# A change to a kernel

A Trainium2 kernel in raw Bass. Each change is traced through the code before it is run; then its result is given, and at the end why.

## The inputs

From the reference program:

~~~python
kernel_name = 'mk_conv_preact_d1_conv_nchw256_294fd3'
_drawn_inputs = setup_inputs
def setup_inputs(seed: int = 0):
    np.random.seed(seed)
    _w = jnp.asarray
    def _rec_inputs():
        import jax
        import jax.numpy as jnp
        _gk = jax.random.key(seed)
        x = -0.000125 + 0.9999 * jax.random.normal(jax.random.fold_in(_gk, 1), (32, 256, 64, 64), jnp.float32)
        return x
    x = _rec_inputs()
    def _L0_conv_setup():
        import jax, jax.numpy as jnp
        import numpy as np
        K = 3
        key = jax.random.key(seed)
        k1, k2 = jax.random.split(key)
        B, CIN, COUT, L = (32, 256, 256, 64)
        x = jax.random.normal(k1, (B, CIN, L, L), dtype=jnp.float32)
        rng = jnp.sqrt(jnp.asarray(1.0 / (CIN * K * K), dtype=jnp.float32))
        weight = (jax.random.uniform(k2, (COUT, CIN, K, K), dtype=jnp.float32) - 0.5) * 2.0 * rng
        return {'x': x, 'weight': weight}
    _L0_conv_all = _L0_conv_setup()
    _L0_conv_in = {k: v for k, v in _L0_conv_all.items() if k in ('weight', )}
    del _L0_conv_all
    return {
        "x": x,
        "L0_conv_weight": _L0_conv_in["weight"],
    }
def setup_inputs(seed=0):
    import zlib
    import numpy as np
    out = dict(_drawn_inputs(seed))
    spreads = {}
    factors = {}
    for name, (base, spread) in spreads.items():
        noise = np.random.default_rng([zlib.crc32(name.encode()), seed]).standard_normal(out[name].shape)
        drawn = base * np.exp(spread * noise) if base else spread * noise
        out[name] = jnp.asarray(drawn.astype(out[name].dtype))
    for name, factor in factors.items():
        out[name] = (out[name] * factor).astype(out[name].dtype)
    return out
~~~

## The kernel

This version passes the check below. Parts that the changes do not touch are left out, as marked.

~~~python
import concourse.bass as bass
from concourse import mybir
from contextlib import ExitStack
def groupnorm_conv3x3_residual(nc: bass.Bass, x: bass.AP, weight: bass.AP, out: bass.AP):
    f32, f16, i32 = mybir.dt.float32, mybir.dt.float16, mybir.dt.int32
    ALU = mybir.AluOpType
    ACT = mybir.ActivationFunctionType
    AX = mybir.AxisListType
    IMAGES, C, H, W = x.shape
    P = 128
    CH = C // P
    GROUP = C // 32
    HALF = H // 2
    TILES = HALF // 4
    CT = CH * TILES
    HW2 = W // 2
    NPIX = TILES * W
    NCOL = TILES * HW2
    PIECE = HALF * W
    KW = 3
    UCOL = KW * CH * C
    TAP = CH * C
    GN_EPS = 1e-5
    ROW_SCALE = 32.0
    TAP_SCALE = 2.0 ** 14
    TAP_PART = 24.0
    LAST = IMAGES - 1
    A, B, E0, E5 = range(4)
    PAIR_BANKS = (((0, 1), (2, 3)), ((4, 5), (0, 1)))
    END_BANKS = ((2, 3), (4, 5))
    x_v = x.rearrange("n (c p) (h r) w -> n h c p (r w)", p=P, h=2)
    out_v = out.rearrange("n (c p) (h r) w -> n h c p (r w)", p=P, h=2)
    w_v = weight.rearrange("(c p) i a b -> c p (i a b)", p=P)
    with ExitStack() as ctx:
        def sb(name, shape, dt):
            return ctx.enter_context(nc.sbuf_tensor(name, shape, dt))
        def sem(name):
            return ctx.enter_context(nc.semaphore(name))
# ... lines 39 to 44 left out
        u_hi = sb("u_hi", [P, 4, UCOL], f16)
        u_lo = sb("u_lo", [P, 4, UCOL], f16)
        ue_hi = sb("ue_hi", [P, 2, 4, TAP], f16)
        ue_lo = sb("ue_lo", [P, 2, 4, TAP], f16)
        first = sb("first", [P, CH, 2, NPIX], f32)
        extra = sb("extra", [P, 2, NPIX], f32)
        sumdiff = sb("sumdiff", [P, CH, TILES, 2, W], f32)
# ... lines 52 to 64 left out
        wpow = sb("wpow", [P, CH], f32)
        expmask = sb("expmask", [P, CH], i32)
        wrec = sb("wrec", [P, CH], f32)
        unsc = sb("unsc", [P, 7, CH], f32)
        UNSC = (-4.0, 4.0, 1.0, 2.0, -2.0, 6.0, -6.0)
        FROM_A, MINUS_A, FROM_B, TWICE_B, MINUS_TWICE_B, FROM_E, MINUS_E = range(7)
        wT = [v_hi[:, E0:E5 + 1, :].rearrange("p k n -> p (k n)").bitcast(f32)[:, 0:UCOL],
              sumdiff[:, :, :, :, :].rearrange("p c t b w -> p (c t b w)")[:, 0:UCOL],
              first[:, :, :, :].rearrange("p c b n -> p (c b n)")[:, 0:UCOL]]
# ... lines 74 to 78 left out
        tmix = wbuf[:, 0:4 * TAP].rearrange("p (l k n) -> p l k n", l=2, k=2)
        middle = wbuf[:, 2 * UCOL:2 * UCOL + 2 * TAP].rearrange("p (l n) -> p l n", l=2)
        prod = ctx.enter_context(nc.psum_tensor("prod", [P, 8, NPIX], f32))
# ... lines 82 to 94 left out
        tmixed = sem("tmixed")
# ... lines 96 to 99 left out
        u_added = [sem(f"u_added{k}") for k in range(2)]
        outer_added = [sem(f"outer_added{l}") for l in range(2)]
        inner_added = [sem(f"inner_added{l}") for l in range(2)]
# ... lines 103 to 124 left out
        lo_made = sem("lo_made")
        lo_added = [sem(f"lo_added{k}") for k in range(4)]
        first_done = sem("first_done")
        pair_done = sem("pair_done")
        first_ready = sem("first_ready")
        pair_read = sem("pair_read")
        rows_added = sem("rows_added")
        fours_added = sem("fours_added")
        inner_done = sem("inner_done")
        inner_kept = sem("inner_kept")
        end_done = sem("end_done")
        end_read = sem("end_read")
        kept_added = sem("kept_added")
        x_done = sem("x_done")
        def wait_all(eng, *needs):
            needs = [(s, n) for s, n in needs if not isinstance(n, int) or n > 0]
            for s, n in needs:
                if not isinstance(n, int):
                    eng.lower_val(n)
            for s, n in needs:
                eng.wait_ge(s, n)
        def fine_ready(u, k):
            if k == A:
                return (lo_made, CH) if isinstance(u, int) and u == 0 else (lo_added[A], 16 * u)
            return (lo_added[k], 16 * u + 16)
        def kept(c):
            return first[:, 0] if c == 0 else extra
        block = ctx.enter_context(nc.Block())
        @block.sync
        def _(sp):
            def load(i, par, h, c):
                sp.dma_start(xbuf[:, par, h, c, :], x_v[i, h, c]).then_inc(x_loaded[h][c], 16)
            def image(i, par, more):
                for h in range(2):
                    for c in range(CH):
                        sp.wait_ge(x_done, 4 * i + 2 * h + c + 1)
                        sp.dma_start(out_v[i, h, c], xbuf[:, par, h, c, :]).then_inc(stored[h][c], 16)
                    for c in range(CH if more else 0):
                        wait_all(sp, (stored[h][c], 16 * i + 16), (x_loaded[h][c], 16 * i + 32))
                        load(i + 2, par, h, c)
            for c in range(CH):
                sp.dma_start(wraw[c], w_v[c]).then_inc(w_loaded[c], 16)
            for c in range(CH):
                for h in range(2):
                    load(0, 0, h, c)
            for h in range(2):
                if h == 1:
                    for l in range(2):
                        sp.wait_ge(inner_added[l], 16)
                for c in range(CH):
                    sp.wait_ge(x_loaded[h][c], 16)
                    load(1, 1, h, c)
            with sp.Fori(0, IMAGES // 2 - 1) as two:
                image(2 * two, 0, True)
                image(2 * two + 1, 1, True)
            image(LAST - 1, 0, False)
            image(LAST, 1, False)
            for h in range(2):
                for c in range(CH):
                    sp.wait_ge(stored[h][c], 16 * IMAGES)
        @block.gpsimd
        def _(pool):
            pool.memset(ident[:, :], 0.0).then_inc(const_step, 1)
            pool.memset(zrow[:, :, :], 0.0)
            edges = diff[:, :, :, :, :].rearrange("p c t r w -> p (c t r) w")
            pool.memset(edges[:, :, 0:1], 0.0)
            pool.memset(edges[:, :, W + 1:W + 2], 0.0)
            pool.memset(sums[:, :], 0.0)
            pool.memset(squares[:, :], 0.0)
            pool.wait_ge(const_step, 1)
            pool.affine_select(out=ident[:, :], in_=ident[:, :], compare_op=ALU.not_equal, fill=1.0,
                               base=0, pattern=[[-1, P]], channel_multiplier=1).then_inc(const_ready, 1)
            def add_weights(n, dst, src, done):
                pool.wait_ge(u_minus, n)
                pool.dma_start(dst, src, accum_op=ALU.add).then_inc(done, 16)
            def add_item(n):
                pool.wait_ge(nhi_ready, n)
                pool.dma_start(v_lo[:, item_kind(n), :], item[:, n % 2, :],
                               accum_op=ALU.add).then_inc(lo_added[item_kind(n)], 16)
            for k in range(2):
                add_weights(k + 1, u_lo[:, 2 + k, :], fours[k], u_added[k])
            for l in range(2):
                add_weights(3 + l, ue_lo[:, l, 0:2, :],
                            wT[2 * l].rearrange("p (b n) -> p b n", b=KW)[:, 0:3:2, :], outer_added[l])
            add_item(1)
            add_item(2)
            for l in range(2):
                add_weights(5 + l, ue_lo[:, l, 2:4, :], tmix[:, l], inner_added[l])
            for n in range(3, 8 * IMAGES):
                pool.wait_ge(nhi_ready, n)
                pool.dma_start(v_lo[:, item_kind(n), :], item[:, n % 2, :],
                               accum_op=ALU.add).then_inc(lo_added[item_kind(n)], 16)
        @block.scalar
        def _(act):
            def add_up(i, par, h, c):
                before = 2 * c + h if isinstance(i, int) and i == 0 else 4 * i + 2 * h + c
                wait_all(act, (x_loaded[h][c], 16 * (i + 1)), (squares_ready, CH * i), (sums_ready, before))
                nc.scalar.activation(xbuf[:, par, h, c, :], xbuf[:, par, h, c, :], ACT.Copy,
                                     accum_out=sums[:, CH * h + c:CH * h + c + 1]).then_inc(sums_ready, 1)
            def square_up(i, par, c):
                wait_all(act, (negmean_ready, i + 1), (squares_ready, CH * i + c), (diff_ready, 2 * i))
                nc.scalar.activation(xn[:, :, 1:HALF + 1, :].rearrange("p c r w -> p c (r w)"),
                                     xbuf[:, par, :, c, :], ACT.Square, bias=negmean[:, c:c + 1],
                                     accum_out=squares[:, c:c + 1]).then_inc(squares_ready, 1)
            def root_up(i):
                act.wait_ge(variance_ready, i + 1)
                nc.scalar.activation(gn[:, 1, :], gn[:, 0, :], ACT.Sqrt).then_inc(root_ready, 1)
            def norm_edges(i, h):
                wait_all(act, (diff_ready, 2 * i + h), (gain_ready, i + 1 if h == 0 else 0))
                if h == 1:
                    nc.scalar.activation(xn[:, :, 0, :], xn[:, :, HALF, :], ACT.Copy).then_inc(edge_copied, 1)
                    act.wait_ge(edge_copied, i + 1)
                nc.scalar.activation(xn[:, :, 0 if h == 0 else HALF + 1, :], zrow[:, :, :], ACT.Copy)
            def norm_rows(i, par, h, c):
                ins = nc.scalar.activation(xn[:, c, 1:HALF + 1, :].rearrange("p r w -> p (r w)"),
                                           xbuf[:, par, h, c, :], ACT.Identity,
                                           bias=shift[:, c:c + 1], scale=gain[:, c:c + 1])
                if h == 0:
                    ins = nc.scalar.activation(xn[:, c, HALF + 1, :], xbuf[:, par, 1, c, 0:W], ACT.Identity,
                                               bias=shift[:, c:c + 1], scale=gain[:, c:c + 1])
                ins.then_inc(norm_ready, 1)
            def normalise(i, par, h):
                norm_edges(i, h)
                norm_rows(i, par, h, 0)
                norm_rows(i, par, h, 1)
            def minus_high(u, k):
                n = 4 * u + k
                free = (pair_done, 4 * u + 2 * k - 2) if k < E0 else (end_done, 4 * u)
                wait_all(act, (rows_ready, n + 1), free)
                nc.scalar.activation(v_lo[:, k, :], item[:, k % 2, :], ACT.Copy,
                                     scale=-1.0).then_inc(nhi_ready, 1)
            def high(u, k):
                nc.scalar.activation(v_hi[:, k, :], item[:, k % 2, :], ACT.Copy).then_inc(hi_ready, 1)
            def copy_first(u, k, c):
                bank = prod[:, PAIR_BANKS[k][c][0], :]
                slot = ((x_done, 2 * u - 1) if c == 0 else (pair_read, 4 * u)) if k == A else \
                    (pair_read, 4 * u + c + 1)
                wait_all(act, (first_done, 4 * u + 2 * k + c + 1), slot)
                ins = nc.scalar.activation(first[:, c, 0, :], bank, ACT.Copy,
                                           scale=unsc[:, FROM_A if k == A else FROM_B, c:c + 1])
                if k == B:
                    ins = nc.scalar.activation(first[:, c, 1, :], bank, ACT.Copy,
                                               scale=unsc[:, TWICE_B, c:c + 1])
                ins.then_inc(first_ready, 1)
            def keep_inner(u, c):
                b0 = END_BANKS[c][0]
                m = prod[:, b0:b0 + 2, :].rearrange("p j (s n) -> p j s n", s=2)
                f = kept(c)[:, :, :].rearrange("p j (s n) -> p j s n", s=2)
                wait_all(act, (inner_done, 2 * u + c + 1),
                         (pair_read, 4 * u + 3) if c == 0 else (x_done, 2 * u))
                nc.scalar.activation(f[:, :, 0, :], m[:, :, 1, :], ACT.Copy, scale=unsc[:, MINUS_E, c:c + 1])
                nc.scalar.activation(f[:, :, 1, :], m[:, :, 0, :], ACT.Copy,
                                     scale=unsc[:, FROM_E, c:c + 1]).then_inc(inner_kept, 1)
            def unit(i, par, h, last=False):
                u = 2 * i + h
                stats = not last
                ahead = not (last and h == 1)
                if h == 0 and stats:
                    add_up(i + 1, 1 - par, 0, 0)
                copy_first(u, A, 0)
                minus_high(u, E0)
                if h == 1 and stats:
                    root_up(i + 1)
                high(u, E0)
                if h == 0 and stats:
                    add_up(i + 1, 1 - par, 0, 1)
                copy_first(u, A, 1)
                minus_high(u, E5)
                if h == 1 and stats:
                    norm_edges(i + 1, 0)
                    norm_rows(i + 1, 1 - par, 0, 0)
                high(u, E5)
                if h == 1 and stats:
                    norm_rows(i + 1, 1 - par, 0, 1)
                if h == 0 and stats:
                    add_up(i + 1, 1 - par, 1, 0)
                copy_first(u, B, 0)
                if h == 0 and stats:
                    add_up(i + 1, 1 - par, 1, 1)
                if ahead:
                    minus_high(u + 1, A)
                    high(u + 1, A)
                copy_first(u, B, 1)
                keep_inner(u, 0)
                keep_inner(u, 1)
                if ahead:
                    minus_high(u + 1, B)
                    high(u + 1, B)
                if h == 0 and stats:
                    square_up(i + 1, 1 - par, 0)
                    square_up(i + 1, 1 - par, 1)
                if h == 1 and not last:
                    normalise(i + 1, 1 - par, 1)
            def unit_first():
                norm_edges(0, 1)
                norm_rows(0, 0, 1, 0)
                act.wait_ge(outer_added[1], 16)
                act.wait_ge(tmixed, 2)
                copy_first(0, A, 0)
                norm_rows(0, 0, 1, 1)
                act.wait_ge(u_added[0], 16)
                minus_high(0, E0)
                act.wait_ge(outer_added[0], 16)
                act.wait_ge(tmixed, 1)
                high(0, E0)
                for l in range(2):
                    act.wait_ge(tmixed, l + 1)
                    high_weights(ue_hi[:, l, 2:4, :], tmix[:, l], 1.0)
                    minus_weights(ue_lo[:, l, 2:4, :], tmix[:, l])
                copy_first(0, A, 1)
                minus_high(0, E5)
                high(0, E5)
                add_up(1, 1, 0, 0)
                copy_first(0, B, 0)
                minus_high(1, A)
                copy_first(0, B, 1)
                keep_inner(0, 0)
                high(1, A)
                keep_inner(0, 1)
                add_up(1, 1, 0, 1)
                add_up(1, 1, 1, 0)
                add_up(1, 1, 1, 1)
                minus_high(1, B)
                high(1, B)
                square_up(1, 1, 0)
                square_up(1, 1, 1)
            def image(i, par, last=False):
                if isinstance(i, int) and i == 0:
                    unit_first()
                else:
                    unit(i, par, 0, last)
                unit(i, par, 1, last)
            def minus_weights(dst, src):
                nc.scalar.activation(dst, src, ACT.Copy, scale=-1.0).then_inc(u_minus, 1)
            def high_weights(dst, src, factor):
                nc.scalar.activation(dst, src, ACT.Copy, scale=factor).then_inc(u_hi_ready, 1)
            act.wait_ge(const_ready, 1)
            nc.scalar.activation(extra[:, 0, 0:1], zrow[:, 0, 0:1], ACT.Sqrt).then_inc(table_ready, 1)
            act.wait_ge(table_ready, 1)
            act.wait_ge(wrec_ready, 1)
            nc.scalar.activation(wraw[0], wraw[0], ACT.Copy, scale=wrec[:, 0:1]).then_inc(w_scaled_act, 1)
            for c in range(CH):
                for h in range(2):
# ... lines 368 to 384 left out
            nc.scalar.activation(v_hi[:, A, part:2 * part], item[:, 0, part:2 * part],
                                 ACT.Copy).then_inc(hi_ready, 1)
            act.wait_ge(mixed, 6)
            high_weights(u_hi[:, 3, :], fours[1], 1.0)
            for k in range(2):
                minus_weights(u_lo[:, 2 + k, :], fours[k])
            outer_taps = [wT[2 * l].rearrange("p (b n) -> p b n", b=KW)[:, 0:3:2, :] for l in range(2)]
            for l in range(2):
                high_weights(ue_hi[:, l, 0:2, :], outer_taps[l], 1.0)
                minus_weights(ue_lo[:, l, 0:2, :], outer_taps[l])
            for l in range(2):
                nc.scalar.activation(middle[:, l, :], wT[2 * l][:, TAP:2 * TAP], ACT.Copy,
                                     scale=0.5).then_inc(middle_ready, 1)
            minus_high(0, B)
            high(0, B)
# ... lines 400 to 402 left out
            image(LAST, 1, last=True)
        @block.tensor
        def _(pe):
            def pair(u, k, c, first_unit=False):
                if first_unit and c == 0 and k == A:
                    pe.wait_ge(u_ready, 2)
                if first_unit and c == 0 and k == B:
                    for n in range(2):
                        pe.wait_ge(u_added[n], 16)
                halves = first_unit and k == A and c == 0
                if c == 0 and not halves:
                    wait_all(pe, (hi_ready, 4 * u + k + 1), fine_ready(u, k))
                if k == A:
                    free = (pair_read, 4 * u) if c == 0 else (end_read, 2 * u - 1)
                else:
                    free = (end_read, 2 * u) if c == 0 else (pair_read, 4 * u + 1)
                wait_all(pe, free)
                hi, lo = (v[:, k, :].rearrange("p (c t j w) -> p c t j w", c=CH, t=TILES, j=2)
                          for v in (v_hi, v_lo))
                for b in range(2):
                    bank = prod[:, PAIR_BANKS[k][c][b], :].rearrange("p (t w) -> p t w", w=W)
                    n = 0
                    taps = [(kw, ci) for kw in (1, 0, 2) for ci in range(CH)]
                    if halves:
                        taps = [(kw, ci) for ci in range(CH) for kw in (1, 0, 2)]
                    for kw, ci in taps:
                        if halves and b == 0 and kw == 1:
                            pe.wait_ge(lo_made, ci + 1)
                        o0, o1 = max(0, 1 - kw), W - max(0, kw - 1)
                        col = (kw * CH + ci) * C + c * P
                        for w, v in ((u_hi, hi), (u_hi, lo), (u_lo, hi)):
                            ins = nc.tensor.matmul(bank[:, :, o0:o1], w[:, 2 * k + b, col:col + P],
                                                   v[:, ci, :, b, o0 + kw - 1:o1 + kw - 1],
                                                   start=(n == 0), stop=(n == 3 * KW * CH - 1))
                            n += 1
                    ins.then_inc(first_done if b == 0 else pair_done, 1)
            def end_terms(l, c, q, half, opens, closes):
                hi, lo = (v[:, E0 + l, :].rearrange("p (q c n) -> p q c n", q=4, c=CH) for v in (v_hi, v_lo))
                bank = prod[:, END_BANKS[c][l], half * NCOL:(half + 1) * NCOL]
                n = 0
                for ci in range(CH):
                    col = ci * C + c * P
                    for w, v in ((ue_hi, hi), (ue_hi, lo), (ue_lo, hi)):
                        ins = nc.tensor.matmul(bank, w[:, l, q, col:col + P], v[:, q, ci, :],
                                               start=(opens and n == 0),
                                               stop=(closes and n == 3 * CH - 1), skip_group_check=True)
                        n += 1
                return ins
            def inner(u, first_unit=False):
                for c in range(CH):
                    wait_all(pe, (pair_read, 4 * u + 2 + c))
                    for l in range(2):
                        if c == 0:
                            wait_all(pe, (hi_ready, 4 * u + E0 + l + 1), fine_ready(u, E0 + l))
                            if first_unit:
                                pe.wait_ge(outer_added[l], 16)
                                pe.wait_ge(inner_added[l], 16)
                        end_terms(l, c, 2, 0, True, False)
                        ins = end_terms(l, c, 3, 1, False, False)
                    ins.then_inc(inner_done, 1)
            def outer(u):
                for c in range(CH):
                    pe.wait_ge(inner_kept, 2 * u + c + 1)
                    for l in range(2):
                        end_terms(l, c, 0, 0, False, True)
                        ins = end_terms(l, c, 1, 1, False, True)
                        ins.then_inc(end_done, 1)
            def unit(i, h, last=False, first=False):
                u = 2 * i + h
                first_unit = first and h == 0
                stats = not last
                pair(u, A, 0, first_unit)
                pair(u, A, 1)
                pair(u, B, 0, first_unit)
                pair(u, B, 1)
                inner(u, first_unit)
                outer(u)
            def image(i, last=False, first=False):
                unit(i, 0, last, first)
                unit(i, 1, last, first)
            pe.wait_ge(const_ready, 1)
            def turn(tap, c):
                for ci in range(CH):
# ... lines 486 to 504 left out
        def _(dve):
# ... lines 506 to 517 left out
            def centre(i):
                dve.wait_ge(sums_ready, 4 * (i + 1))
                group_total(sums[:, :], 8 * i, -1.0)
                nc.vector.tensor_tensor(negmean[:, :], total[:, 0:CH], total[:, CH:2 * CH],
                                        ALU.add).then_inc(negmean_ready, 1)
            GN_STEPS = 4
            def variance(i):
                wait_all(dve, (squares_ready, CH * (i + 1)), (norm_ready, 2 * CH * i))
                group_total(squares[:, :], 8 * i + 4, 1.0)
                nc.vector.tensor_scalar(gn[:, 0, :], total[:, 0:CH], GN_EPS, None,
                                        ALU.add).then_inc(variance_ready, 1)
            def make_gain(i):
                step = GN_STEPS * i
                var, root, y, t = (gn[:, n, :] for n in range(4))
                dve.wait_ge(root_ready, i + 1)
                nc.vector.reciprocal(y, root).then_inc(gn_step, 1)
                dve.wait_ge(gn_step, step + 1)
                nc.vector.tensor_tensor(t, var, y, ALU.mult).then_inc(gn_step, 1)
                dve.wait_ge(gn_step, step + 2)
                nc.vector.tensor_tensor(root, t, y, ALU.mult).then_inc(gn_step, 1)
                dve.wait_ge(gn_step, step + 3)
                nc.vector.tensor_scalar(t, root, -0.5 * ROW_SCALE, 1.5 * ROW_SCALE, ALU.mult,
                                        ALU.add).then_inc(gn_step, 1)
                dve.wait_ge(gn_step, step + 4)
                nc.vector.tensor_tensor(gain[:, :], t, y, ALU.mult).then_inc(gain_made, 1)
                dve.wait_ge(gain_made, i + 1)
                nc.vector.tensor_tensor(shift[:, :], negmean[:, :], gain[:, :],
                                        ALU.mult).then_inc(gain_ready, 1)
# ... lines 546 to 553 left out
            def rows_a(u):
                set_free(u, A)
                v = item[:, A % 2, :].rearrange("p (c t m) -> p c t m", c=CH, t=TILES)
                for c in range(CH):
                    wait_all(dve, (norm_ready, CH * u + c + 1))
                    tiles = xn[:, c, 1:1 + HALF, :].rearrange("p (t r) w -> p t (r w)", r=4)
                    lower, upper = tiles[:, :, 0:2 * W], tiles[:, :, 2 * W:4 * W]
                    ins = nc.vector.scalar_tensor_tensor(v[:, c], lower, -4.0, upper, ALU.mult, ALU.add)
                ins.then_inc(pq_ready, 1)
                pq = item[:, A % 2, :].rearrange("p (n j w) -> p n j w", j=2, w=W)
                dve.wait_ge(pq_ready, u)
                nc.vector.tensor_tensor(pq[:, :, 0, :], pq[:, :, 1, :], pq[:, :, 0, :],
                                        ALU.add).then_inc(sum_ready, 1)
                dve.wait_ge(sum_ready, u)
                nc.vector.scalar_tensor_tensor(pq[:, :, 1, :], pq[:, :, 1, :], 2.0, pq[:, :, 0, :], ALU.mult,
                                               ALU.subtract).then_inc(rows_ready, 1)
# ... lines 570 to 597 left out
            def rows_b(u):
                wait_all(dve, (rows_ready, 4 * u), (norm_ready, CH * u + CH))
                flat = diff[:, :, :, :, :].rearrange("p c t r w -> p c (t r) w")
                nc.vector.tensor_tensor(flat[:, :, :, 1:W + 1], xn[:, :, 2:HALF + 2, :], xn[:, :, 0:HALF, :],
                                        ALU.subtract).then_inc(diff_ready, 1)
                set_free(u, B)
                v = item[:, B % 2, :].rearrange("p (n j w) -> p n j w", j=2, w=W)
                d1, d2 = dif[:, :, 1, 1:W + 1], dif[:, :, 2, 1:W + 1]
                dve.wait_ge(diff_ready, u + 1)
                nc.vector.scalar_tensor_tensor(v[:, :, 0, :], d1, 2.0, d2, ALU.mult, ALU.add)
                nc.vector.scalar_tensor_tensor(v[:, :, 1, :], d1, -2.0, d2, ALU.mult,
                                               ALU.add).then_inc(rows_ready, 1)
            def rows_end(u, l):
                k, r = E0 + l, 3 * l
                wait_all(dve, (rows_ready, 4 * u + k))
                z = dif[:, :, r, :]
                nc.vector.scalar_tensor_tensor(z, dif[:, :, l, :], -4.0, dif[:, :, l + 2, :], ALU.mult,
                                               ALU.add).then_inc(end_row, 1)
                set_free(u, k)
                v = item[:, k % 2, :].rearrange("p (q n m) -> p q n m", q=4, m=HW2)
                planar = v[:, 0:2]
                left, right = (z[:, :, a:a + W].rearrange("p n (m s) -> p s n m", s=2) for a in (0, 2))
                mid = z[:, :, 1:W + 1].rearrange("p n (m s) -> p s n m", s=2)
                dve.wait_ge(end_row, 2 * u + l + 1)
                nc.vector.tensor_tensor(planar[:, 0], left[:, 0], right[:, 0], ALU.subtract)
                nc.vector.tensor_tensor(planar[:, 1], right[:, 1], left[:, 1], ALU.subtract)
                nc.vector.tensor_tensor(v[:, 2], mid[:, 0], mid[:, 1], ALU.add)
                nc.vector.tensor_tensor(v[:, 3], mid[:, 1], mid[:, 0], ALU.subtract).then_inc(rows_ready, 1)
            def gather_pair(u, k, c):
                m = prod[:, PAIR_BANKS[k][c][1], :].rearrange("p (t w) -> p t w", w=W)
                f = [first[:, c, b, :].rearrange("p (t w) -> p t w", w=W) for b in range(2)]
                pos, neg = (unsc[:, n, c:c + 1] for n in ((FROM_A, MINUS_A) if k == A else (FROM_B, MINUS_TWICE_B)))
                wait_all(dve, (first_ready, 4 * u + 2 * k + c + 1), (pair_done, 4 * u + 2 * k + c + 1),
                         (fours_added, u) if k == A else (rows_added, u + 1))
                nc.vector.scalar_tensor_tensor(sumdiff[:, c, :, 0, :], m, pos, f[0], ALU.mult, ALU.add)
                nc.vector.scalar_tensor_tensor(sumdiff[:, c, :, 1, :], m, neg, f[k],
                                               ALU.mult, ALU.add).then_inc(pair_read, 1)
            both = sumdiff[:, :, :, :, :].rearrange("p c t b w -> p (c t) (b w)")
            def row_pairs(par, h):
                return xbuf[:, par, h].rearrange("p c (t s m) -> p (c t) s m", s=2, m=2 * W)
            def add_a(u, par, h):
                xr = row_pairs(par, h)
                dve.wait_ge(pair_read, 4 * u + 2)
                nc.vector.tensor_tensor(xr, xr, both.unsqueeze(2).broadcast_to([P, CT, 2, 2 * W]),
                                        ALU.add).then_inc(rows_added, 1)
            def add_b(u, par, h):
                xr = row_pairs(par, h)
                dve.wait_ge(pair_read, 4 * u + 4)
                nc.vector.tensor_tensor(xr[:, :, 0, :], xr[:, :, 0, :], both, ALU.add)
                nc.vector.scalar_tensor_tensor(xr[:, :, 1, :], both, 4.0, xr[:, :, 1, :], ALU.mult,
                                               ALU.add).then_inc(fours_added, 1)
            def gather_ends(u, par, h):
                for c in range(CH):
                    b0 = END_BANKS[c][0]
                    wait_all(dve, (inner_kept, 2 * u + c + 1), (end_done, 4 * u + 2 * c + 2))
                    f = kept(c)[:, :, :].rearrange("p j n -> p (j n)")
                    nc.vector.scalar_tensor_tensor(f, prod[:, b0:b0 + 2, :].rearrange("p j n -> p (j n)"),
                                                   unsc[:, FROM_E, c:c + 1], f, ALU.mult,
                                                   ALU.add).then_inc(end_read, 1)
                    xe = xbuf[:, par, h, c, :].rearrange("p (t r m s) -> p r s t m", r=4, m=HW2, s=2)
                    f = kept(c)[:, :, :].rearrange("p j (s t m) -> p j s t m", s=2, m=HW2)
                    wait_all(dve, (end_read, 2 * u + c + 1), (fours_added, u + 1))
                    nc.vector.tensor_tensor(xe[:, 0], xe[:, 0], f[:, 0], ALU.add)
                    nc.vector.tensor_tensor(xe[:, 3], xe[:, 3], f[:, 1], ALU.add).then_inc(x_done, 1)
            def gather_last(u, par, h):
# ... lines 663 to 670 left out
                for c in range(CH):
                    for l in range(2):
                        m = prod[:, END_BANKS[c][l], :].rearrange("p (s t m) -> p s t m", s=2, m=HW2)
                        wait_all(dve, (kept_added, 2 * c + l + 1), (end_done, 4 * u + 2 * c + l + 1))
                        for s in range(2):
                            xs = rows(c)[:, 3 * l, s]
                            ins = nc.vector.scalar_tensor_tensor(xs, m[:, s], unsc[:, FROM_E, c:c + 1], xs, ALU.mult, ALU.add)
                    ins.then_inc(x_done, 1)
            def unit(i, par, h, last=False):
                u = 2 * i + h
                stats = not last
                ahead = not (last and h == 1)
                rows_end(u, 0)
                gather_pair(u, A, 0)
                if h == 1 and stats:
                    variance(i + 1)
                rows_end(u, 1)
                if h == 1 and stats:
                    make_gain(i + 1)
                gather_pair(u, A, 1)
                add_a(u, par, h)
                if ahead:
                    rows_a(u + 1)
                gather_pair(u, B, 0)
                if ahead:
                    rows_b(u + 1)
                gather_pair(u, B, 1)
                add_b(u, par, h)
                if h == 0 and stats:
                    centre(i + 1)
                if ahead:
                    gather_ends(u, par, h)
                else:
                    gather_last(u, par, h)
            def image(i, par, last=False):
                unit(i, par, 0, last)
                unit(i, par, 1, last)
# ... lines 708 to 772 left out
def item_kind(n):
    return n % 4
_INS = ['x', 'L0_conv_weight']
_OUTS = [((32, 256, 64, 64), 'float32')]
def kernel(**inputs):
# ... lines 778 to 783 left out
    for name in _INS:
        a = _np.ascontiguousarray(inputs[name])
        arrays[f"in_{name}_dram"] = a
        args.append(nc.dram_tensor(f"in_{name}_dram", a.shape, _mybir.dt.from_np(a.dtype), kind="ExternalInput").ap())
    for i, (shape, dtype) in enumerate(_OUTS):
        dt = _mybir.dt.from_np(_np.dtype(dtype))
        args.append(nc.dram_tensor(f"out_{i}_dram", shape, dt, kind="ExternalOutput").ap())
# ... lines 791 to 795 left out
~~~

## The check

Each version is built for the chip and then run in the instruction-level simulator with its race detector on. The run must end, and the outputs must be finite and agree with the reference within bounds. A version can fail by a data race, a semaphore race, a deadlock, NaN or inf, wrong values, a read of memory that it has not written, or a refusal by the build. The simulator fills memory that was never written with NaN and refuses most reads of bytes that still belong to an earlier tile.

## Change 1, to the kernel above

~~~diff
--- before.py
+++ after.py
@@ -26,8 +26,8 @@
     TAP_PART = 24.0
     LAST = IMAGES - 1
     A, B, E0, E5 = range(4)
-    PAIR_BANKS = (((0, 1), (2, 3)), ((4, 5), (0, 1)))
-    END_BANKS = ((2, 3), (4, 5))
+    PAIR_BANKS = ((0, 1), (2, 3))
+    END_BANKS = ((4, 5), (6, 7))
     x_v = x.rearrange("n (c p) (h r) w -> n h c p (r w)", p=P, h=2)
     out_v = out.rearrange("n (c p) (h r) w -> n h c p (r w)", p=P, h=2)
     w_v = weight.rearrange("(c p) i a b -> c p (i a b)", p=P)
@@ -65,9 +65,9 @@
         wpow = sb("wpow", [P, CH], f32)
         expmask = sb("expmask", [P, CH], i32)
         wrec = sb("wrec", [P, CH], f32)
-        unsc = sb("unsc", [P, 7, CH], f32)
-        UNSC = (-4.0, 4.0, 1.0, 2.0, -2.0, 6.0, -6.0)
-        FROM_A, MINUS_A, FROM_B, TWICE_B, MINUS_TWICE_B, FROM_E, MINUS_E = range(7)
+        unsc = sb("unsc", [P, 8, CH], f32)
+        UNSC = (-4.0, 4.0, -8.0, 1.0, 4.0, -2.0, 6.0, -6.0)
+        FROM_A, MINUS_A, TWICE_A, FROM_B, FOUR_B, MINUS_TWICE_B, FROM_E, MINUS_E = range(8)
         wT = [v_hi[:, E0:E5 + 1, :].rearrange("p k n -> p (k n)").bitcast(f32)[:, 0:UCOL],
               sumdiff[:, :, :, :, :].rearrange("p c t b w -> p (c t b w)")[:, 0:UCOL],
               first[:, :, :, :].rearrange("p c b n -> p (c b n)")[:, 0:UCOL]]
@@ -127,6 +127,7 @@
         first_done = sem("first_done")
         pair_done = sem("pair_done")
         first_ready = sem("first_ready")
+        sum_copied = sem("sum_copied")
         pair_read = sem("pair_read")
         rows_added = sem("rows_added")
         fours_added = sem("fours_added")
@@ -148,7 +149,7 @@
                 return (lo_made, CH) if isinstance(u, int) and u == 0 else (lo_added[A], 16 * u)
             return (lo_added[k], 16 * u + 16)
         def kept(c):
-            return first[:, 0] if c == 0 else extra
+            return first[:, c]
         block = ctx.enter_context(nc.Block())
         @block.sync
         def _(sp):
@@ -208,9 +209,10 @@
                             wT[2 * l].rearrange("p (b n) -> p b n", b=KW)[:, 0:3:2, :], outer_added[l])
             add_item(1)
             add_item(2)
-            for l in range(2):
-                add_weights(5 + l, ue_lo[:, l, 2:4, :], tmix[:, l], inner_added[l])
-            for n in range(3, 8 * IMAGES):
+            add_weights(5, ue_lo[:, 0, 2:4, :], tmix[:, 0], inner_added[0])
+            add_item(3)
+            add_weights(6, ue_lo[:, 1, 2:4, :], tmix[:, 1], inner_added[1])
+            for n in range(4, 8 * IMAGES):
                 pool.wait_ge(nhi_ready, n)
                 pool.dma_start(v_lo[:, item_kind(n), :], item[:, n % 2, :],
                                accum_op=ALU.add).then_inc(lo_added[item_kind(n)], 16)
@@ -256,22 +258,21 @@
             def high(u, k):
                 nc.scalar.activation(v_hi[:, k, :], item[:, k % 2, :], ACT.Copy).then_inc(hi_ready, 1)
             def copy_first(u, k, c):
-                bank = prod[:, PAIR_BANKS[k][c][0], :]
-                slot = ((x_done, 2 * u - 1) if c == 0 else (pair_read, 4 * u)) if k == A else \
-                    (pair_read, 4 * u + c + 1)
-                wait_all(act, (first_done, 4 * u + 2 * k + c + 1), slot)
-                ins = nc.scalar.activation(first[:, c, 0, :], bank, ACT.Copy,
-                                           scale=unsc[:, FROM_A if k == A else FROM_B, c:c + 1])
-                if k == B:
-                    ins = nc.scalar.activation(first[:, c, 1, :], bank, ACT.Copy,
-                                               scale=unsc[:, TWICE_B, c:c + 1])
-                ins.then_inc(first_ready, 1)
+                n = 4 * u + 2 * k + c + 1
+                wait_all(act, (first_done, n), (pair_read, n - 2))
+                nc.scalar.activation(extra[:, c, :], prod[:, PAIR_BANKS[k][c], :], ACT.Copy,
+                                     scale=unsc[:, TWICE_A if k == A else FOUR_B, c:c + 1]).then_inc(first_ready, 1)
+            def copy_sum(u, k, c):
+                wait_all(act, (pair_done, 4 * u + 2 * k + c + 1),
+                         (fours_added, u) if k == A else (rows_added, u + 1))
+                nc.scalar.activation(sumdiff[:, c, :, 0, :],
+                                     prod[:, PAIR_BANKS[k][c], :].rearrange("p (t w) -> p t w", w=W), ACT.Copy,
+                                     scale=unsc[:, FROM_A if k == A else FROM_B, c:c + 1]).then_inc(sum_copied, 1)
             def keep_inner(u, c):
                 b0 = END_BANKS[c][0]
                 m = prod[:, b0:b0 + 2, :].rearrange("p j (s n) -> p j s n", s=2)
                 f = kept(c)[:, :, :].rearrange("p j (s n) -> p j s n", s=2)
-                wait_all(act, (inner_done, 2 * u + c + 1),
-                         (pair_read, 4 * u + 3) if c == 0 else (x_done, 2 * u))
+                wait_all(act, (inner_done, 2 * u + c + 1), (x_done, 2 * u + c - 1))
                 nc.scalar.activation(f[:, :, 0, :], m[:, :, 1, :], ACT.Copy, scale=unsc[:, MINUS_E, c:c + 1])
                 nc.scalar.activation(f[:, :, 1, :], m[:, :, 0, :], ACT.Copy,
                                      scale=unsc[:, FROM_E, c:c + 1]).then_inc(inner_kept, 1)
@@ -279,75 +280,79 @@
                 u = 2 * i + h
                 stats = not last
                 ahead = not (last and h == 1)
+                copy_first(u, A, 0)
+                minus_high(u, E0)
+                high(u, E0)
+                copy_first(u, A, 1)
+                minus_high(u, E5)
+                high(u, E5)
+                copy_sum(u, A, 0)
                 if h == 0 and stats:
                     add_up(i + 1, 1 - par, 0, 0)
-                copy_first(u, A, 0)
-                minus_high(u, E0)
+                if h == 1 and stats:
+                    square_up(i + 1, 1 - par, 1)
+                copy_sum(u, A, 1)
+                if h == 0 and stats:
+                    add_up(i + 1, 1 - par, 0, 1)
                 if h == 1 and stats:
                     root_up(i + 1)
-                high(u, E0)
-                if h == 0 and stats:
-                    add_up(i + 1, 1 - par, 0, 1)
-                copy_first(u, A, 1)
-                minus_high(u, E5)
-                if h == 1 and stats:
                     norm_edges(i + 1, 0)
                     norm_rows(i + 1, 1 - par, 0, 0)
-                high(u, E5)
+                copy_first(u, B, 0)
+                if h == 0 and stats:
+                    add_up(i + 1, 1 - par, 1, 0)
                 if h == 1 and stats:
                     norm_rows(i + 1, 1 - par, 0, 1)
-                if h == 0 and stats:
-                    add_up(i + 1, 1 - par, 1, 0)
-                copy_first(u, B, 0)
+                copy_first(u, B, 1)
                 if h == 0 and stats:
                     add_up(i + 1, 1 - par, 1, 1)
                 if ahead:
                     minus_high(u + 1, A)
+                copy_sum(u, B, 0)
+                if ahead:
                     high(u + 1, A)
-                copy_first(u, B, 1)
+                copy_sum(u, B, 1)
                 keep_inner(u, 0)
                 keep_inner(u, 1)
+                if h == 0 and stats:
+                    square_up(i + 1, 1 - par, 0)
                 if ahead:
                     minus_high(u + 1, B)
                     high(u + 1, B)
-                if h == 0 and stats:
-                    square_up(i + 1, 1 - par, 0)
-                    square_up(i + 1, 1 - par, 1)
                 if h == 1 and not last:
                     normalise(i + 1, 1 - par, 1)
             def unit_first():
                 norm_edges(0, 1)
                 norm_rows(0, 0, 1, 0)
-                act.wait_ge(outer_added[1], 16)
-                act.wait_ge(tmixed, 2)
-                copy_first(0, A, 0)
+                act.wait_ge(u_added[1], 16)
+                copy_sum(0, A, 0)
                 norm_rows(0, 0, 1, 1)
+                copy_sum(0, A, 1)
                 act.wait_ge(u_added[0], 16)
                 minus_high(0, E0)
                 act.wait_ge(outer_added[0], 16)
                 act.wait_ge(tmixed, 1)
                 high(0, E0)
-                for l in range(2):
-                    act.wait_ge(tmixed, l + 1)
-                    high_weights(ue_hi[:, l, 2:4, :], tmix[:, l], 1.0)
-                    minus_weights(ue_lo[:, l, 2:4, :], tmix[:, l])
-                copy_first(0, A, 1)
+                inner_weights(0)
+                copy_first(0, B, 0)
                 minus_high(0, E5)
                 high(0, E5)
-                add_up(1, 1, 0, 0)
-                copy_first(0, B, 0)
+                copy_first(0, B, 1)
+                inner_weights(1)
+                copy_sum(0, B, 0)
                 minus_high(1, A)
-                copy_first(0, B, 1)
+                copy_sum(0, B, 1)
+                act.wait_ge(outer_added[1], 16)
                 keep_inner(0, 0)
                 high(1, A)
                 keep_inner(0, 1)
+                add_up(1, 1, 0, 0)
                 add_up(1, 1, 0, 1)
                 add_up(1, 1, 1, 0)
                 add_up(1, 1, 1, 1)
                 minus_high(1, B)
                 high(1, B)
                 square_up(1, 1, 0)
-                square_up(1, 1, 1)
             def image(i, par, last=False):
                 if isinstance(i, int) and i == 0:
                     unit_first()
@@ -358,6 +363,10 @@
                 nc.scalar.activation(dst, src, ACT.Copy, scale=-1.0).then_inc(u_minus, 1)
             def high_weights(dst, src, factor):
                 nc.scalar.activation(dst, src, ACT.Copy, scale=factor).then_inc(u_hi_ready, 1)
+            def inner_weights(l):
+                act.wait_ge(tmixed, l + 1)
+                high_weights(ue_hi[:, l, 2:4, :], tmix[:, l], 1.0)
+                minus_weights(ue_lo[:, l, 2:4, :], tmix[:, l])
             act.wait_ge(const_ready, 1)
             nc.scalar.activation(extra[:, 0, 0:1], zrow[:, 0, 0:1], ACT.Sqrt).then_inc(table_ready, 1)
             act.wait_ge(table_ready, 1)
@@ -388,10 +397,12 @@
             high_weights(u_hi[:, 3, :], fours[1], 1.0)
             for k in range(2):
                 minus_weights(u_lo[:, 2 + k, :], fours[k])
+            copy_first(0, A, 0)
             outer_taps = [wT[2 * l].rearrange("p (b n) -> p b n", b=KW)[:, 0:3:2, :] for l in range(2)]
             for l in range(2):
                 high_weights(ue_hi[:, l, 0:2, :], outer_taps[l], 1.0)
                 minus_weights(ue_lo[:, l, 0:2, :], outer_taps[l])
+            copy_first(0, A, 1)
             for l in range(2):
                 nc.scalar.activation(middle[:, l, :], wT[2 * l][:, TAP:2 * TAP], ACT.Copy,
                                      scale=0.5).then_inc(middle_ready, 1)
@@ -403,39 +414,42 @@
             image(LAST, 1, last=True)
         @block.tensor
         def _(pe):
-            def pair(u, k, c, first_unit=False):
-                if first_unit and c == 0 and k == A:
+            def pair(u, k, first_unit=False):
+                if first_unit and k == A:
                     pe.wait_ge(u_ready, 2)
-                if first_unit and c == 0 and k == B:
+                elif first_unit:
                     for n in range(2):
                         pe.wait_ge(u_added[n], 16)
-                halves = first_unit and k == A and c == 0
-                if c == 0 and not halves:
+                if not (first_unit and k == A):
                     wait_all(pe, (hi_ready, 4 * u + k + 1), fine_ready(u, k))
-                if k == A:
-                    free = (pair_read, 4 * u) if c == 0 else (end_read, 2 * u - 1)
-                else:
-                    free = (end_read, 2 * u) if c == 0 else (pair_read, 4 * u + 1)
-                wait_all(pe, free)
                 hi, lo = (v[:, k, :].rearrange("p (c t j w) -> p c t j w", c=CH, t=TILES, j=2)
                           for v in (v_hi, v_lo))
                 for b in range(2):
-                    bank = prod[:, PAIR_BANKS[k][c][b], :].rearrange("p (t w) -> p t w", w=W)
-                    n = 0
-                    taps = [(kw, ci) for kw in (1, 0, 2) for ci in range(CH)]
-                    if halves:
-                        taps = [(kw, ci) for ci in range(CH) for kw in (1, 0, 2)]
-                    for kw, ci in taps:
-                        if halves and b == 0 and kw == 1:
-                            pe.wait_ge(lo_made, ci + 1)
-                        o0, o1 = max(0, 1 - kw), W - max(0, kw - 1)
-                        col = (kw * CH + ci) * C + c * P
-                        for w, v in ((u_hi, hi), (u_hi, lo), (u_lo, hi)):
-                            ins = nc.tensor.matmul(bank[:, :, o0:o1], w[:, 2 * k + b, col:col + P],
-                                                   v[:, ci, :, b, o0 + kw - 1:o1 + kw - 1],
-                                                   start=(n == 0), stop=(n == 3 * KW * CH - 1))
-                            n += 1
-                    ins.then_inc(first_done if b == 0 else pair_done, 1)
+                    for c in range(CH):
+                        halves = first_unit and k == A and b == 0 and c == 0
+                        bank = prod[:, PAIR_BANKS[k][c], :].rearrange("p (t w) -> p t w", w=W)
+                        done = 4 * u + 2 * k + c
+                        if b == 0:
+                            wait_all(pe, (pair_read, done - 3), (sum_copied, done - 3))
+                        else:
+                            wait_all(pe, (first_ready, done + 1))
+                        n = 0
+                        taps = [(kw, ci) for kw in (1, 0, 2) for ci in range(CH)]
+                        if halves:
+                            taps = [(kw, ci) for ci in range(CH) for kw in (1, 0, 2)]
+                        for kw, ci in taps:
+                            if halves and kw == 1:
+                                pe.wait_ge(lo_made, ci + 1)
+                            o0, o1 = max(0, 1 - kw), W - max(0, kw - 1)
+                            col = (kw * CH + ci) * C + c * P
+                            for w, v in ((u_hi, hi), (u_hi, lo), (u_lo, hi)):
+                                ins = nc.tensor.matmul(bank[:, :, o0:o1], w[:, 2 * k + b, col:col + P],
+                                                       v[:, ci, :, b, o0 + kw - 1:o1 + kw - 1],
+                                                       start=(b == 0 and n == 0),
+                                                       stop=(b == 1 and n == 3 * KW * CH - 1),
+                                                       skip_group_check=True)
+                                n += 1
+                        ins.then_inc(first_done if b == 0 else pair_done, 1)
             def end_terms(l, c, q, half, opens, closes):
                 hi, lo = (v[:, E0 + l, :].rearrange("p (q c n) -> p q c n", q=4, c=CH) for v in (v_hi, v_lo))
                 bank = prod[:, END_BANKS[c][l], half * NCOL:(half + 1) * NCOL]
@@ -450,7 +464,7 @@
                 return ins
             def inner(u, first_unit=False):
                 for c in range(CH):
-                    wait_all(pe, (pair_read, 4 * u + 2 + c))
+                    wait_all(pe, (end_read, 2 * u + c - 1))
                     for l in range(2):
                         if c == 0:
                             wait_all(pe, (hi_ready, 4 * u + E0 + l + 1), fine_ready(u, E0 + l))
@@ -471,10 +485,8 @@
                 u = 2 * i + h
                 first_unit = first and h == 0
                 stats = not last
-                pair(u, A, 0, first_unit)
-                pair(u, A, 1)
-                pair(u, B, 0, first_unit)
-                pair(u, B, 1)
+                pair(u, A, first_unit)
+                pair(u, B, first_unit)
                 inner(u, first_unit)
                 outer(u)
             def image(i, last=False, first=False):
@@ -624,25 +636,24 @@
                 nc.vector.tensor_tensor(v[:, 2], mid[:, 0], mid[:, 1], ALU.add)
                 nc.vector.tensor_tensor(v[:, 3], mid[:, 1], mid[:, 0], ALU.subtract).then_inc(rows_ready, 1)
             def gather_pair(u, k, c):
-                m = prod[:, PAIR_BANKS[k][c][1], :].rearrange("p (t w) -> p t w", w=W)
-                f = [first[:, c, b, :].rearrange("p (t w) -> p t w", w=W) for b in range(2)]
-                pos, neg = (unsc[:, n, c:c + 1] for n in ((FROM_A, MINUS_A) if k == A else (FROM_B, MINUS_TWICE_B)))
-                wait_all(dve, (first_ready, 4 * u + 2 * k + c + 1), (pair_done, 4 * u + 2 * k + c + 1),
-                         (fours_added, u) if k == A else (rows_added, u + 1))
-                nc.vector.scalar_tensor_tensor(sumdiff[:, c, :, 0, :], m, pos, f[0], ALU.mult, ALU.add)
-                nc.vector.scalar_tensor_tensor(sumdiff[:, c, :, 1, :], m, neg, f[k],
+                n = 4 * u + 2 * k + c + 1
+                m = prod[:, PAIR_BANKS[k][c], :].rearrange("p (t w) -> p t w", w=W)
+                neg = unsc[:, MINUS_A if k == A else MINUS_TWICE_B, c:c + 1]
+                wait_all(dve, (first_ready, n), (pair_done, n), (fours_added, u) if k == A else (rows_added, u + 1))
+                nc.vector.scalar_tensor_tensor(sumdiff[:, c, :, 1, :], m, neg,
+                                               extra[:, c, :].rearrange("p (t w) -> p t w", w=W),
                                                ALU.mult, ALU.add).then_inc(pair_read, 1)
             both = sumdiff[:, :, :, :, :].rearrange("p c t b w -> p (c t) (b w)")
             def row_pairs(par, h):
                 return xbuf[:, par, h].rearrange("p c (t s m) -> p (c t) s m", s=2, m=2 * W)
             def add_a(u, par, h):
                 xr = row_pairs(par, h)
-                dve.wait_ge(pair_read, 4 * u + 2)
+                wait_all(dve, (sum_copied, 4 * u + 2), (pair_read, 4 * u + 2))
                 nc.vector.tensor_tensor(xr, xr, both.unsqueeze(2).broadcast_to([P, CT, 2, 2 * W]),
                                         ALU.add).then_inc(rows_added, 1)
             def add_b(u, par, h):
                 xr = row_pairs(par, h)
-                dve.wait_ge(pair_read, 4 * u + 4)
+                wait_all(dve, (sum_copied, 4 * u + 4), (pair_read, 4 * u + 4))
                 nc.vector.tensor_tensor(xr[:, :, 0, :], xr[:, :, 0, :], both, ALU.add)
                 nc.vector.scalar_tensor_tensor(xr[:, :, 1, :], both, 4.0, xr[:, :, 1, :], ALU.mult,
                                                ALU.add).then_inc(fours_added, 1)
@@ -681,23 +692,21 @@
                 stats = not last
                 ahead = not (last and h == 1)
                 rows_end(u, 0)
+                rows_end(u, 1)
                 gather_pair(u, A, 0)
+                gather_pair(u, A, 1)
                 if h == 1 and stats:
                     variance(i + 1)
-                rows_end(u, 1)
-                if h == 1 and stats:
                     make_gain(i + 1)
-                gather_pair(u, A, 1)
                 add_a(u, par, h)
                 if ahead:
                     rows_a(u + 1)
+                    rows_b(u + 1)
                 gather_pair(u, B, 0)
-                if ahead:
-                    rows_b(u + 1)
                 gather_pair(u, B, 1)
-                add_b(u, par, h)
                 if h == 0 and stats:
                     centre(i + 1)
+                add_b(u, par, h)
                 if ahead:
                     gather_ends(u, par, h)
                 else:
~~~

### Trace

1. Hunks in order.
- Bank tables: pairs use one bank per (k,c), banks 0–3; ends use 4–7.
- `unsc` grows to 8 rows, with new names TWICE_A and FOUR_B.
- New semaphore `sum_copied`; `kept(c)` becomes `first[:, c]`.
- Pool: item 3 moves between inner weight adds 5 and 6.
- ACT: `copy_first` writes `extra[:, c]`, new `copy_sum` writes `sumdiff[..,0,:]`, `keep_inner` has a new wait, and `unit`, `unit_first` and the preamble are reordered.
- PE: `pair` runs b=0 for both c, then b=1 accumulating into the same bank; `inner` waits on `end_read`.
- DVE: `gather_pair` writes only the difference, `add_a`/`add_b` also wait on `sum_copied`, and `rows_end`, `rows_b` and `centre` move.

2. Arithmetic. Let M0, M1 be the b=0 and b=1 products. After b=1 the bank holds M0+M1.
- A sum: -4(M0+M1), as before. A difference: -8·M0 + 4(M0+M1) = 4·M1 - 4·M0; the old one was 4·M1 + (-4·M0).
- B sum: 1·(M0+M1). B difference: 4·M0 - 2(M0+M1) = 2·M0 - 2·M1, as before.
- UNSC order: index 2 is -8, 3 is 1, 4 is 4, 5 is -2, 6 is 6, 7 is -6, matching the names. The filling line is left out; it ran over seven entries before, and the two constants grew together.

3. Accumulation flags. `start=(b == 0 and n == 0)` falls on kw=1, where o0=0 and o1=W, so the opening matmul covers all 512 columns of one 2 KiB bank. Kw 0 and 2 and all of b=1 then add. The two c groups open together lie in different banks, so neither start clears the other's bits. The ACT read between b=0 and b=1 is a synchronised read of a partial sum, which the Trainium skill's PSUM page allows. `keep_inner` already makes one under `skip_group_check=True`.

4. Is a pair bank free when b=0 rewrites it? With done=4u+2k+c, the bank's last readers belong to count 4(u-1)+2k+c+1 = done-3 of both `pair_read` and `sum_copied`; both are waited for. For u=1, A, c=0: both ≥ 1. For u=63, B, c=1: 255-3=252, unit 62's fourth. B=1 waits `(first_ready, done + 1)`, so `copy_first` has finished reading.

5. `extra[:, c]`: `copy_first` waits `pair_read` ≥ n-2, where n-2 is the preceding pair of the same c and the last reader of that slot. At u=0, A, the counts are -1 and 0 and are dropped; only ACT itself wrote `extra` before, and it has waited for that write with `act.wait_ge(table_ready, 1)`. `gather_pair` waits `first_ready` ≥ n before reading. The slot is safe.

6. `sumdiff`: `copy_sum` waits `(fours_added, u)` for A and `(rows_added, u + 1)` for B, that is, until `add_b` of u-1 or `add_a` of u has read it. ACT writes row 0 and DVE row 1, which are disjoint bytes. `add_a` and `add_b` wait for both counters at 4u+2 and 4u+4.

7. End buffers. `gather_ends(u-1, c)` brings `x_done` to 2(u-1)+c+1 = 2u+c-1, exactly what `keep_inner` waits for, and `end_read` to the same number, which `inner` waits for. `keep_inner`'s ACT read of unit u-1 precedes that through `inner_kept`. Banks 4–7 no longer meet pair banks, and `copy_first` and `gather_pair` no longer use `first`, so dropping the pair waits is sound.

8. Start-up aliases. `first` is wT[2]; its first write is now `keep_inner(0,0)`, after `act.wait_ge(outer_added[1], 16)` and after `inner_weights(1)`, which waits `tmixed` 2. `sumdiff` is wT[1]; `copy_sum(0,A,0)` follows `mixed` 6 and the new `u_added[1]` wait. DVE's own first write of `sumdiff` used to follow ACT's `outer_added[1]`/`tmixed` waits through `first_ready`. Those waits never named `u_added[1]`, so if `fours[1]` lies there, DVE's ordering must come from its left-out preamble, which is unchanged. `fours` itself is left out.

9. Is `unsc` written before the earlier `copy_first(0, A, 0)`? Its writer is not printed. ACT has waited `wrec_ready` and `mixed` 6 by then, and `first_done` needs `u_ready` 2. No printed line shows a fault.

10. Start-up deadlock? `copy_first(0,A,0)` needs `first_done` 1: PE needs `u_ready` 2 and `lo_made`, whose makers are partly left out, and no printed wait leads from them to the later ACT work. PE b=0, c=1 needs nothing more, so `copy_first(0,A,1)` passes. ACT then makes middle and B. Pool order w5, item 3, w6, item 4 matches ACT order `inner_weights(0)`, `minus_high(0,E5)`, `inner_weights(1)`, `minus_high(1,A)`. `copy_first(0,B,0)` needs `pair_read` 1, after both `rows_end` calls; slot 1 there was B's, whose high and low work is already issued. `centre(1)` before `add_b` needs `sums_ready` 8; the four `add_up` calls follow `keep_inner(0,1)`, whose waits are `inner_done` 2 and a dropped 0. No cycle.

11. Middle trip, h=1, u=2i+1. ACT: `copy_sum(A,0)`, `square_up(.,1)` (`diff_ready` 2i+2 was reached in unit 2i), `copy_sum(A,1)`, `root_up`. DVE: both A gathers, then `variance`, which needs those squares; `make_gain`; `add_a`, whose `sum_copied` 4u+2 precedes `root_up` on ACT. `rows_a(u+1)` c=1 needs the second `norm_rows`, behind `copy_first(B,0)`, which needs only `pair_read` 4u+1 and PE. `rows_b(u+1)` needs E5's slot, released early. `copy_sum(B,0)` needs `rows_added` u+1, already passed by DVE. It flows. With h=0, `centre` needs `add_up(.,1,1)`, ahead of `copy_sum(B,0)`; `square_up(.,0)` needs `centre`, which precedes `add_b`. The last unit drops the ahead calls on both sides; `gather_last` is partly left out.

12. `minus_high` reuse: `pair_done` still counts A0, A1, B0, B1, because b=1 runs c=0 then c=1. Thus 4u-2 and 4u still mean that the previous unit's reads of v_lo are over.

13. Same bank, two engines: after `pair_done` n, ACT's `copy_sum` and DVE's `gather_pair` read bank (k,c) with nothing ordering them. The Trainium skill's PSUM page says that on the chip even ScalarE-read with VectorE-read in one bank and quadrant raises a collision. That is a real hardware hazard. For the check, both accesses are reads of settled bytes and no value depends on their order; a byte-based race needs a write. Whether the detector counts read against read as a bank conflict is not shown by any line.

14. Legality: ACT reads PSUM f32 and writes SBUF with a [P,1] scale; DVE takes one PSUM tensor input, with `extra` in SBUF. SBUF grows by eight bytes per partition.

15. Weighing: values, flags, slot counts and wait cycles all close. The riskiest new access is the mid-group read of the pair bank, closed by `wait_all(pe, (first_ready, done + 1))`. The remaining risk is the unordered pair of bank reads in step 13, which would be reported as a bank conflict if read pairs are judged. The forecast is a pass, with that doubt.

Verdict before the run: it passes the check (chance of passing: 64 in 100).

### Result

The version failed with a data race.

~~~text
PsumBankConflict: PSUM bank conflict (core 0): DVE READ(prod) and the earlier Activation READ(prod) both use PSUM bank 0, partitions 0-31, and nothing orders them: the earlier instruction is Activation instruction #36 and engine DVE is only synchronized with Activation instructions through #32.
Prior Instruction I-838 : ACT Activation wait:S[pair_done]>=1 out=[dt.float32@sumdiff_set:[[2048, 128], [128, 8], [1, 64]]] in=[dt.float32@prod_set:[[4096, 128], [1, 512]], 0, dt.float32@unsc_set:[[16, 128], [1, 1]], 0] func=ActivationFunctionType.Copy  update:S[sum_copied]++1
Current Instruction I-6952 : DVE TensorScalarPtr wait:S[pair_done]>=1 out=[dt.float32@sumdiff_set+64:[[2048, 128], [128, 8], [1, 64]]] in=[dt.float32@prod_set:[[4096, 128], [1, 512]], dt.float32@unsc_set+2:[[16, 128], [1, 1]], dt.float32@extra_set:[[1024, 128], [1, 512]]] op0=AluOpType.mult reverse0=False op1=AluOpType.add reverse1=False apply_transpose=False is_tensor_scalar_addr=False is_scalar_tensor_tensor=True is_tensor_tensor_scan=False negate_second_output=False  update:S[pair_read]++1
~~~

## Trying a fix

Step 13 found it: Activation #36, `copy_sum(0, A, 0)` (I-838), and DVE's `gather_pair` (I-6952) both read bank 0 on `pair_done` 1. `first_ready` covers Activation only through #32. `gather_pair` needs `sum_copied` n, which orders all four pairs.

~~~diff
--- before.py
+++ after.py
@@ -640,5 +640,6 @@
                 m = prod[:, PAIR_BANKS[k][c], :].rearrange("p (t w) -> p t w", w=W)
                 neg = unsc[:, MINUS_A if k == A else MINUS_TWICE_B, c:c + 1]
-                wait_all(dve, (first_ready, n), (pair_done, n), (fours_added, u) if k == A else (rows_added, u + 1))
+                wait_all(dve, (first_ready, n), (pair_done, n), (sum_copied, n),
+                         (fours_added, u) if k == A else (rows_added, u + 1))
                 nc.vector.scalar_tensor_tensor(sumdiff[:, c, :, 1, :], m, neg,
                                                extra[:, c, :].rearrange("p (t w) -> p t w", w=W),
~~~

`copy_sum` raises `sum_copied` to n = 4u+2k+c+1, so each DVE read follows the ACT read of that bank. No cycle appears: ahead of `copy_sum(u, B, 0)`, ACT needs `rows_a(u + 1)`, which DVE issues before `gather_pair(u, B, 0)`; `copy_first(0, B, 0)` follows `copy_sum(0, A, 0)`. Both `rows_end` calls and `centre` keep their suppliers. A fault hidden in the left-out preamble or end-bank use remains possible, but a pass is expected. Chance of passing: 85 in 100.

The patched version passed the check.

In the run the check found no unordered pair read and no fault in the places behind them; it was not on a chip. The patch cures the fault and gives up the two reads' overlap. `first_ready` does not reach "through #32": between `copy_first(0, A, 0)`, whose increment DVE's first `gather_pair` waits for, and `high(0, B)`, likely #32, ACT issues four weight copies and more. DVE's wait for that `high` would be the one that reaches #32, through the left-out `set_free`. "ahead of `copy_sum(u, B, 0)`" fails for unit 0, where `minus_high(1, A)` follows it. The `pair_done` wait is now redundant.

## Why change 1 failed

The deciding rule is in the message and in the Trainium skill's PSUM page: two different engines on one bank and quadrant collide, reads against reads included. Before the change, `copy_first` read `PAIR_BANKS[k][c][0]` and `gather_pair` read `PAIR_BANKS[k][c][1]`, with `first_ready` ordering them as well. On a chip, overlapping reads mean status 1004 and mostly wrong data for the readers.

The trace in hindsight. Step 13 found the exact pair and then let it go: "a byte-based race needs a write". That was assumed. The check names a data race without limiting it to a write, and step 13 itself cited the page that counts ScalarE-read against VectorE-read. Unit 0's first A pair meets it already, so the forecast should have been a failure. Step 15 also misranked the risks: it called the mid-group read the riskiest new access, but that read is ordered by `first_ready`, and the two unordered reads were not.

Step 6 was right about disjoint `sumdiff` bytes but checked only the destinations of the two instructions, not their common source bank.

Step 8 left a second point open: what orders DVE's early write of `sumdiff`, which is `wT[1]`, after the last use of the weights there. Whether the failing version had a fault there rests on left-out lines, and no run shows one. Its words that DVE's ordering "must come from its left-out preamble" claim too much. Within one ring a later packet's write comes after an earlier packet's read, so where the two DMAs use the same rings, the old path through `outer_added[1]` also covered the earlier read of `fours[1]`. The change moved `copy_first(0, A, 0)` ahead of that wait and so took it out of DVE's path. In the patched version `gather_pair` waits for `sum_copied`, which follows `act.wait_ge(u_added[1], 16)`.

To carry over. When a change makes ScalarE and VectorE both read one PSUM bank in the same quadrant, look for a semaphore that orders the two reads against each other; a common wait on the matmul's semaphore does not, and the bank rule counts two reads as a conflict.
